# A change to a kernel

A Trainium2 kernel in raw Bass. Each change is traced through the code before it is run; then its result is given, and at the end why.

## The inputs

From the reference program:

~~~python
kernel_name = 'mk_gnn_preln_d1_gnn_r8_a946c1'
~~~

The reference program's inputs, by name, type and shape:

~~~text
x: float32 [12500, 256]
src: int32 [212500]
dst: int32 [212500]
L0_gnn_g0: float32 [256]
L0_gnn_b0: float32 [256]
L0_gnn_W1a: float32 [256, 256]
L0_gnn_b1a: float32 [256]
L0_gnn_g1: float32 [256]
L0_gnn_bt1: float32 [256]
L0_gnn_W1b: float32 [256, 256]
L0_gnn_b1b: float32 [256]
L0_gnn_W2a: float32 [256, 256]
L0_gnn_b2a: float32 [256]
L0_gnn_g2: float32 [256]
L0_gnn_bt2: float32 [256]
L0_gnn_W2b: float32 [256, 256]
L0_gnn_b2b: float32 [256]
~~~

## The kernel

This version passes the check below. Parts that the changes do not touch are left out, as marked.

~~~python
import math
from contextlib import ExitStack
import concourse.bass as bass
from concourse import mybir
P = 128
N = 12500
D = 256
E = 212500
KC = D // P
LN_EPS = 1e-5
BN_EPS = 1e-5
NB = (N + P - 1) // P
NPAD = NB * P
LAST = N - (NB - 1) * P
CH = 7
NCH = NB // CH
LB = NCH // 2
NPAIR = NB // 2
PB = 4
G = 8
GE = G * P
NG = (E + GE - 1) // GE
TAIL = E - (NG - 1) * GE
R = 4
RW = 272
DP = 260
NALL = NG * NB
NC_G = (NG + P - 1) // P
FAR = 1.0e6
PLAIN = 24
FIRST = PLAIN * GE
STEP = 64
STRIDE = GE + STEP
REACH = 95
WIN = STRIDE + 2 * REACH
SHIFTS = 8
NGR = 197
NODES_PER_GROUP = GE * N / E
FIRST_NODE = FIRST * N / E
NODE_TOL = 32
BASE_MAX = float(N - 100)
LEAST = [max(STEP * (g - PLAIN) + FIRST_NODE - NODE_TOL - REACH, g * NODES_PER_GROUP - P) for g in range(NGR)]
MOST = [LEAST[g] + 2 * NODE_TOL + 2 ** SHIFTS for g in range(NGR)]
BLOCK_END = [max(g for g in range(NGR) if LEAST[g] < P * (b + 1)) for b in range(NB)]
BLOCKS_AFTER = [[b for b in range(NB) if BLOCK_END[b] == g] for g in range(NGR)]
BLOCKS_REACHED = [min(NB, int(MOST[g] // P) + 2) for g in range(NGR)]
SLOT = [g % R if g < NGR else R - 2 + (g - NGR) % 2 for g in range(NG)]
SLOT_BEFORE = [max([h for h in range(g) if SLOT[h] == SLOT[g]], default=None) for g in range(NG)]
QUADS = NGR // R
PREP_GROUPS = [(max(PLAIN, c * P), min(NGR, (c + 1) * P)) for c in range(NC_G)]
PREP_STAGES = SHIFTS + 8
PREP_AT = [{i + 2: i for i in range(PREP_STAGES)}, {2 * i + 40: i for i in range(PREP_STAGES)}]
assert NB % (2 * CH) == 0 and TAIL < GE and NG < NC_G * P
assert E - N + FIRST_NODE + NODE_TOL <= NGR * GE and STEP + 2 * REACH < 2 ** SHIFTS
assert len(BLOCKS_AFTER[NGR - 1]) == 2 and max(len(x) for x in BLOCKS_AFTER[:NGR - 1]) == 1
assert max(PREP_AT[0]) < PLAIN - R and max(PREP_AT[1]) < P - R
F32 = mybir.dt.float32
I32 = mybir.dt.int32
ALU = mybir.AluOpType
ACT = mybir.ActivationFunctionType
def build(nc, x, src, dst, g0, b0, W1a, b1a, g1, bt1, W1b, b1b, W2a, b2a, g2, bt2, W2b, b2b, out):
    tables = [nc.dram_tensor(f"node_rows_{i}", (NPAD, D), F32, kind="Internal").ap() for i in range(2)]
    layers = [(W1a, b1a, g1, bt1, W1b, b1b), (W2a, b2a, g2, bt2, W2b, b2b)]
    ctx = ExitStack()
    with ctx:
        def sb(name, shape, dt=F32):
            return ctx.enter_context(nc.sbuf_tensor(name, shape, dt))
        def pb(name, shape):
            return ctx.enter_context(nc.psum_tensor(name, shape, F32))
        def sem(name):
            return ctx.enter_context(nc.semaphore(name))
        acc = sb("acc", [P, (NB + 1) * DP])
        rows = sb("rows", [P, R * G * RW])
        def ring_rows(i, width):
            at = i * NC_G * (GE + 1)
            return rows[:, at:at + NC_G * width].rearrange("p (c e) -> p c e", e=width)
        dst_full = ring_rows(0, GE + 1)
        dst_given = dst_full[:, :, 0:GE]
        node_steps, src_rows, src_above = [ring_rows(i, GE) for i in range(1, 4)]
        edge_ints = sb("edge_ints", [P, NC_G * GE], I32)
        src_int = edge_ints[:, :].rearrange("p (c e) -> p c e", e=GE)
        src_all = edge_ints[:, 0:NG * G]
        window_ints = sb("window_ints", [P, NC_G * (GE + 1)], I32)
        dst_int = window_ints[:, :].rearrange("p (c e) -> p c e", e=GE + 1)
        dst_all = sb("dst_all", [P, NG * G])
        work = sb("work", [P, 2 * NC_G * GE])
        dst_rows = work[:, 0:NC_G * GE].rearrange("p (c e) -> p c e", e=GE)
        edge_tmp = work[:, NC_G * GE:2 * NC_G * GE].rearrange("p (c e) -> p c e", e=GE)
        node_major = work[:, 0:2 * D].rearrange("p (u f) -> p u f", f=D)
        scaled = work[:, 2 * D:4 * D].rearrange("p (u f) -> p u f", f=D)
        feat_major = work[:, 4 * D:(4 + CH) * D].rearrange("p (u k f) -> p u k f", k=KC, f=P)
        pre_relu = work[:, (4 + CH) * D:(6 + CH) * D].rearrange("p (u f) -> p u f", f=D)
        WIN_DST, WIN_TMP = 6 * D, 6 * D + WIN + 1
        work_ints = work[:, :].bitcast(I32)
        win_dst = work_ints[:, WIN_DST:WIN_DST + WIN + 1]
        win_tmp = work_ints[:, WIN_TMP:WIN_TMP + WIN]
        win_src = window_ints[:, 0:WIN]
        group_dst = work[:, WIN_DST:WIN_DST + GE]
        group_tmp = work[:, WIN_TMP:WIN_TMP + GE]
        group_src = window_ints[:, :].bitcast(F32)[:, 0:GE]
        onehot = sb("onehot", [P, 2, G, P])
        iota_row = sb("iota_row", [P, P])
        part_col = sb("part_col", [P, 1])
        ident = sb("ident", [P, P])
        ones = sb("ones", [P, P])
        block_start = sb("block_start", [P, NB])
        block_starts_next = sb("block_starts_next", [P, NB - 1])
        group_no = sb("group_no", [P, NC_G])
        first_block = sb("first_block", [P, NC_G])
        first_lane = sb("first_lane", [P, NC_G])
        first_node = sb("first_node", [P, 1], I32)
        first_node_col = sb("first_node_col", [P, 1])
        window_ends = sb("window_ends", [P, NC_G, 2], I32)
        ends_above = sb("ends_above", [P, NC_G, 2])
        node_line = sb("node_line", [P, 5, NC_G])
        window_base = sb("window_base", [P, NC_G])
        offset_col = sb("offset_col", [P, 3])
        regular = sb("regular", [P, 1])
        self_scale = sb("self_scale", [P, NB])
        self_tmp = sb("self_tmp", [P, NB])
        checks = sb("checks", [P, 8])
        check_sum = sb("check_sum", [P, 8])
        faults = sb("faults", [P, 1])
        keep = sb("keep", [P, 1])
        fold_from = sb("fold_from", [P, 1])
        group_base = sb("group_base", [P, NC_G])
        in_first = sb("in_first", [P, NG])
        in_second = sb("in_second", [P, NG])
        group_col = sb("group_col", [1, NG], I32)
        is_general = sb("is_general", [1, 1], I32)
        w_a = [sb(f"w_a{i}", [P, KC, D]) for i in range(2)]
        w_b = [sb(f"w_b{i}", [P, KC, D]) for i in range(2)]
        vec = sb("vec", [P, 8, KC])
        bias_b = [sb(f"bias_b{i}", [P, D]) for i in range(2)]
        ln_stats = sb("ln_stats", [P, CH, 6])
        ln_mv = sb("ln_mv", [P, LB, CH, 2])
        ln_var = sb("ln_var", [P, LB, CH])
        ln_root = sb("ln_root", [P, LB, CH])
        ln_half = sb("ln_half", [P, CH])
        ln_scale = sb("ln_scale", [P, LB, CH])
        ln_bias = sb("ln_bias", [P, LB, CH])
        bn_stats = sb("bn_stats", [P, KC, NB * 6])
        bn_mv = sb("bn_mv", [P, KC, 2])
        bn_rstd = sb("bn_rstd", [P, KC])
        bn_scale = sb("bn_scale", [P, KC])
        bn_shift = sb("bn_shift", [P, KC])
        bn_var = sb("bn_var", [P, KC])
        bn_root = sb("bn_root", [P, KC])
        bn_half = sb("bn_half", [P, KC])
        diag = sb("diag", [P, 2, KC, P])
        affine_rows = sb("affine_rows", [P, 2, D])
        agg_ps = [pb(f"agg_ps{i}", [P, 512]) for i in range(2)]
        tr_ps = [pb(f"tr_ps{i}", [P, 512]) for i in range(2)]
        lane_ps = pb("lane_ps", [P, 512])
        mm_ps = [pb(f"mm_ps{i}", [P, 512]) for i in range(2)]
        set_ps = pb("set_ps", [P, 512])
        pair_ps = tr_ps + mm_ps
        x_loaded = [sem(f"x_loaded{i}") for i in range(LB)]
        edges_loaded = sem("edges_loaded")
        consts_loaded = sem("consts_loaded")
        pool_consts = sem("pool_consts")
        pool_setup = sem("pool_setup")
        setup_done = sem("setup_done")
        setup_products = sem("setup_products")
        walk_ready = sem("walk_ready")
        ln_step = sem("ln_step")
        newton_step = sem("newton_step")
        ln_measured = sem("ln_measured")
        ln_scaled = sem("ln_scaled")
        ln_rooted = sem("ln_rooted")
        bn_rooted = sem("bn_rooted")
        ln_ready = sem("ln_ready")
        h_ready = sem("h_ready")
        table_stored = sem("table_stored")
        src_transposed = sem("src_transposed")
        src_ready = sem("src_ready")
        src_plain = sem("src_plain")
        windows_loaded = sem("windows_loaded")
        windows_free = sem("windows_free")
        prep_step = sem("prep_step")
        prep_ready = sem("prep_ready")
        prep_products = sem("prep_products")
        self_ready = sem("self_ready")
        self_added = sem("self_added")
        slot_landed = [sem(f"slot_landed{i}") for i in range(R)]
        onehot_ready = sem("onehot_ready")
        groups_done = sem("groups_done")
        sums_added = sem("sums_added")
        pairs_placed = sem("pairs_placed")
        pairs_done = sem("pairs_done")
        pairs_added = sem("pairs_added")
        transposed = sem("transposed")
        pair_measured = sem("pair_measured")
        sum_scaled = sem("sum_scaled")
        sum_ready = sem("sum_ready")
        sum_transposed = sem("sum_transposed")
        sum_taken = sem("sum_taken")
        z_done = sem("z_done")
# ... lines 199 to 209 left out
        def block_of(b):
            return acc[:, bass.ds(b * DP, D)]
        def half_block(b, k):
            return acc[:, bass.ds(b * DP + k * P, P)]
        def chunk_of(c):
            return acc[:, c * (CH * DP):(c + 1) * (CH * DP)].rearrange("p (k f) -> p k f", f=DP)[:, :, 0:D]
        def dram_chunk(dram, c):
            return dram[c * (CH * P):(c + 1) * (CH * P), :].rearrange("(k p) f -> p k f", p=P)
        def short_chunk(dram, sbuf):
            first = (NCH - 1) * CH * P
            cut = first + (CH - 1) * P
            return ((dram[first:cut, :].rearrange("(k p) f -> p k f", p=P), sbuf[:, 0:CH - 1, :]),
                    (dram[cut:N, :], sbuf[0:LAST, CH - 1, :]))
        def x_slot(i):
            return rows[:, i * CH * D:(i + 1) * CH * D].rearrange("p (k f) -> p k f", f=D)
        def at(table, i):
            return table[0:1, bass.ds(i, 1)]
        def tile_of(slot, t, width):
            return rows[:, (slot * G + t) * RW:(slot * G + t) * RW + width]
        EDGE_PIECES = ((0, P), (P, 64), (P + 64, NG - 1 - P - 64), (NG - 1, 1))
        EDGE_DMAS = 2 * len(EDGE_PIECES) + 1 + 4
        LOW, REST, FULL = FIRST - REACH, P - PLAIN, NGR - 1 - P
        WINDOW_DMAS = (4, 4)
        CONST_DMAS = 6 + 8
        BN = 4
        POOL_LOADED = 4
        POOL_SETUP = 7
        SETUP_CHECKED = 19
        SETUP_LANES = SETUP_CHECKED + 3 + NC_G
        SETUP_FOLDED = SETUP_LANES + 4 + NC_G + 2
        PREP_ROUNDS = 5
        def landed(layer, g):
            before = layer * SLOT.count(SLOT[g]) + SLOT[0:g].count(SLOT[g])
            return (before + 1) * (16 * G)
        def edge_rows(of, at, step, n, width):
            return bass.AP(of.tensor, of.offset + at, [[step, n], [1, width]])
        block = ctx.enter_context(nc.Block())
        @block.sync
        def _(sp):
# ... lines 249 to 262 left out
            def store_rows(t, c, done, count):
                sp.wait_ge(done, count)
                sp.dma_start(dram_chunk(tables[t], c), chunk_of(c)).then_inc(table_stored, 16)
            for c in range(NCH):
                store_rows(0, c, h_ready, c + 1)
            for i, (wa, _, _, _, wb, bb) in enumerate(layers):
                sp.dma_start(w_a[i][:, :, :], wa.rearrange("(k p) f -> p k f", p=P)).then_inc(consts_loaded, 16)
                sp.dma_start(w_b[i][:, :, :], wb.rearrange("(k p) f -> p k f", p=P)).then_inc(consts_loaded, 16)
                sp.dma_start(bias_b[i][:, :], bb.partition_broadcast(P)).then_inc(consts_loaded, 16)
            for i, v in enumerate((g0, b0, b1a, g1, bt1, b2a, g2, bt2)):
                sp.dma_start(vec[:, i, :], v.rearrange("(k p) -> p k", p=P),
                             allow_slow_non_contiguous=True).then_inc(consts_loaded, 16)
            sp.wait_ge(walk_ready, 1)
            for of, to, width in ((dst, win_dst, WIN + 1), (src, win_src, WIN)):
                sp.dma_start(to[0:PLAIN, 0:width], edge_rows(of, 0, STRIDE, PLAIN, width)).then_inc(windows_loaded, 16)
                sp.dma_start(to[PLAIN:P, 0:width], edge_rows(of, LOW, STRIDE, REST, width)).then_inc(windows_loaded, 16)
            sp.wait_ge(windows_free, 1)
            for of, to, width in ((dst, win_dst, WIN + 1), (src, win_src, WIN)):
                at_row = LOW + REST * STRIDE
                sp.dma_start(to[0:FULL, 0:width], edge_rows(of, at_row, STRIDE, FULL, width)).then_inc(windows_loaded, 16)
                at_row += FULL * STRIDE
                sp.dma_start(to[FULL:FULL + 1, 0:E - at_row], edge_rows(of, at_row, STRIDE, 1, E - at_row)
                             ).then_inc(windows_loaded, 16)
            for c in range(NCH):
                store_rows(1, c, y_out, (c + 1) * CH)
            sp.wait_ge(groups_done, NG + NGR)
            def load_again(c):
                sp.dma_start(x_slot(c % 2), dram_chunk(x, c)).then_inc(x_again[c % 2], 16)
            load_again(0)
            load_again(1)
            for c in range(NCH):
                sp.wait_ge(y_out, NB + (c + 1) * CH)
                if c < NCH - 1:
                    sp.dma_start(dram_chunk(out, c), chunk_of(c)).then_inc(out_stored, 16)
                if c < NCH - 3:
                    load_again(c + 2)
                if c == NCH - 3:
                    for dram, sbuf in short_chunk(x, x_slot(1)):
                        sp.dma_start(sbuf, dram).then_inc(x_again[1], 16)
            for dram, sbuf in short_chunk(out, chunk_of(NCH - 1)):
                sp.dma_start(dram, sbuf).then_inc(out_stored, 16)
            sp.wait_ge(out_stored, 16 * (NCH + 1))
        @block.gpsimd
        def _(pool):
            pool.memset(dst_int[:, NC_G - 1, :], N)
            pool.memset(src_int[:, NC_G - 1, :], 0)
            pool.memset(window_ends[:, :, :], N)
            pool.memset(block_of(NB), 0.0)
            pool.memset(block_of(NB - 1), 0.0).then_inc(pool_consts, 1)
            pool.iota(iota_row[:, :], [[1, P]], base=0, channel_multiplier=0, allow_small_or_imprecise_dtypes=True)
            pool.iota(part_col[:, :], [[1, 1]], base=0, channel_multiplier=1, allow_small_or_imprecise_dtypes=True)
            pool.iota(block_start[:, :], [[P, NB]], base=0, channel_multiplier=0, allow_small_or_imprecise_dtypes=True)
            pool.iota(group_no[:, :], [[P, NC_G]], base=0, channel_multiplier=1, allow_small_or_imprecise_dtypes=True)
            pool.memset(checks[:, :], 0.0)
            pool.memset(ones[:, :], 1.0)
            pool.memset(acc[:, :].rearrange("p (b f) -> p b f", f=DP)[:, :, D:D + 1], 1.0).then_inc(pool_consts, 1)
            done = 0
            def setup(ins):
                nonlocal done
                ins.then_inc(pool_setup, 1)
                done += 1
            pool.wait_ge(pool_consts, 2)
            setup(pool.tensor_scalar(ident[:, :], iota_row[:, :], part_col[:, 0:1], None, ALU.is_equal))
            setup(pool.tensor_scalar(block_starts_next[:, :], block_start[:, 0:NB - 1], float(P), None, ALU.add))
            pool.wait_ge(edges_loaded, 16 * EDGE_DMAS)
            setup(pool.tensor_copy(dst_full, dst_int[:, :, :]))
            setup(pool.tensor_copy(src_rows, src_int[:, :, :]))
            assert done == POOL_LOADED
            pool.wait_ge(pool_setup, done)
            setup(pool.tensor_tensor(node_steps, dst_given, dst_full[:, :, 1:GE + 1], ALU.subtract))
            setup(pool.tensor_tensor(src_above, src_rows, dst_given, ALU.subtract))
            pool.wait_ge(pool_setup, done)
            setup(pool.tensor_tensor(dst_rows, node_steps, node_steps, ALU.mult))
            assert done == POOL_SETUP
            pool.wait_ge(setup_done, SETUP_FOLDED - 2)
            pool.wait_ge(src_ready, 1)
            pool.memset(rows[:, :].rearrange("p (t w) -> p t w", w=RW)[:, :, D:D + 1], 1.0).then_inc(pool_consts, 1)
            pool.wait_ge(pool_consts, 3)
            def gather(layer):
                pool.wait_ge(table_stored, 16 * NCH * (layer + 1))
                for g in range(NG):
                    slot, before = SLOT[g], SLOT_BEFORE[g]
                    if layer == 0 and g in (PLAIN, P):
                        pool.wait_ge(src_plain, 1 if g == PLAIN else 2)
                    if before is not None:
                        pool.wait_ge(groups_done, layer * NG + before + 1)
                        if before >= NGR:
                            pool.wait_ge(slot_landed[slot], landed(layer, before))
                    elif layer and slot >= R - 2:
                        pool.wait_ge(slot_landed[slot], landed(0, max(h for h in range(NG) if SLOT[h] == slot)))
                    for j in range(G):
                        pool.indirect_dma_start(
                            tile_of(slot, j, D), None, tables[layer][:, :],
                            bass.IndirectOffsetOnAxis(src_all[:, g * G + j:g * G + j + 1], 0)
                        ).then_inc(slot_landed[slot], 16)
            gather(0)
            gather(1)
            for slot in range(R - 2, R):
                pool.wait_ge(slot_landed[slot], landed(1, max(h for h in range(NG) if SLOT[h] == slot)))
        @block.tensor
        def _(pe):
            pe.sem_inc(y_done, CH)
            pe.sem_inc(sum_transposed, 2)
            pe.wait_ge(pool_setup, POOL_LOADED)
            def tiles_to_columns(rows_of):
                for c in range(NC_G):
                    for j in range(G):
                        bank = pair_ps[c * (G // 4) + j // 4]
                        mm = pe.transpose(bank[:, (j % 4) * P:(j % 4 + 1) * P], rows_of[:, c, j * P:(j + 1) * P], ident[:, :])
                return mm
            tiles_to_columns(src_rows).then_inc(src_transposed, 1)
            pe.wait_ge(setup_done, SETUP_CHECKED)
            pe.matmul(agg_ps[1][:, 0:8], ones[:, :], checks[:, :], start=True, stop=True).then_inc(setup_products, 1)
            pe.wait_ge(setup_done, SETUP_LANES)
            for c in range(NC_G):
                pe.matmul(agg_ps[0][:, c * P:(c + 1) * P], ones[:, :], diag[:, 0, c, :], start=(c == 0), stop=False,
                          skip_group_check=True)
            for c in range(NC_G):
                mm = pe.matmul(agg_ps[0][0:1, D + c * P:D + (c + 1) * P], first_block[:, c:c + 1], ident[:, :],
                               start=False, stop=(c == NC_G - 1), skip_group_check=True)
            mm.then_inc(setup_products, 1)
            pe.matmul(lane_ps[:, 0:P], ones[:, :], diag[:, 1, 0, :], start=True, stop=True).then_inc(setup_products, 1)
            pe.wait_ge(setup_done, SETUP_FOLDED)
            pe.wait_ge(src_ready, 1)
            tiles_to_columns(dst_rows).then_inc(setup_products, 1)
            def transpose_pair(q):
                pe.wait_ge(h_ready, (2 * q + 1) // CH + 1)
                if q >= PB:
                    pe.wait_ge(pair_measured, q - PB + 1)
                for u in range(2):
                    for k in range(KC):
                        at_col = (k * 2 + u) * P
                        mm = pe.transpose(pair_ps[q % PB][:, at_col:at_col + P], half_block(2 * q + u, k), ident[:, :])
                mm.then_inc(transposed, 1)
            def affine_to_rows():
                pe.wait_ge(bn_step, BN + 1)
                for v in range(2):
                    for k in range(KC):
                        mm = pe.matmul(set_ps[:, (v * KC + k) * P:(v * KC + k + 1) * P], ones[:, :], diag[:, v, k, :],
                                       start=(v + k == 0), stop=(v + k == KC), skip_group_check=True)
                mm.then_inc(setup_products, 1)
            def walk(layer):
                width = D + 1 if layer == 0 else D
                def sum_group(g):
                    pe.wait_ge(onehot_ready, layer * NGR + g + 1)
                    pe.wait_ge(slot_landed[g % R], landed(layer, g))
                    for t in range(G):
                        mm = pe.matmul(agg_ps[g % 2][:, 0:width], onehot[:, g % 2, t, :], tile_of(g % R, t, width),
                                       start=(t == 0), stop=(t == G - 1))
                    mm.then_inc(groups_done, 1)
                def prep_product(c, i):
                    pe.wait_ge(prep_ready, c * (PREP_ROUNDS + 1) + i + 1)
                    if i == 0:
                        pe.matmul(set_ps[:, 0:P], ones[:, :], diag[:, 0, c, :], start=True, stop=False, skip_group_check=True)
                        mm = pe.matmul(set_ps[0:1, P:2 * P], first_block[:, c:c + 1], ident[:, :], start=False, stop=True,
                                       skip_group_check=True)
                    else:
                        of = group_dst if i < 3 else group_src
                        for j in range(4):
                            first = ((i - 1) % 2 * 4 + j) * P
                            mm = pe.transpose(set_ps[:, j * P:(j + 1) * P], of[:, first:first + P], ident[:, :])
                    mm.then_inc(prep_products, 1)
                def transpose_sum(b, par):
                    pe.wait_ge(sum_taken, b + (layer * NB + 1))
                    for k in range(KC):
                        of = node_major[:, par, k * P:(k + 1) * P] if layer == 0 else half_block(b, k)
                        mm = pe.transpose(tr_ps[par][:, k * P:(k + 1) * P], of, ident[:, :])
                    mm.then_inc(sum_transposed, 1)
                def first_product(b, par):
                    pe.wait_ge(sum_taken, b + (layer * NB + 3))
                    pe.wait_ge(z_kept, b + (layer * NB + 1))
                    for o in range(KC):
                        for k in range(KC):
                            mm = pe.matmul(mm_ps[par][:, o * P:(o + 1) * P], w_a[layer][:, k, o * P:(o + 1) * P],
                                           feat_major[:, par, k, :], start=(o == 0 and k == 0),
                                           stop=(o == KC - 1 and k == KC - 1), skip_group_check=True)
                    mm.then_inc(z_done, 1)
                def sum_complete(b):
                    if layer == 0:
                        pe.wait_ge(sum_ready, b + 1)
                    else:
                        pe.wait_ge(sums_added, 2 * (layer * NGR + BLOCK_END[b] + 1))
                with pe.If(pe.value_load(is_general[0:1, 0:1], min_val=0, max_val=1) == 0):
                    for g in range(NGR + 2):
                        if g < NGR:
                            sum_group(g)
                        for c in range(NC_G if layer == 0 else 0):
                            i = PREP_AT[c].get(g, 0) - (PREP_STAGES - PREP_ROUNDS)
                            if i >= 0:
                                prep_product(c, i)
                        for b in BLOCKS_AFTER[g - 2] if g >= 2 else []:
                            first_product(b, b % 2)
                        for b in BLOCKS_AFTER[g - 1] if 1 <= g <= NGR else []:
                            sum_complete(b)
                            transpose_sum(b, b % 2)
                    pe.sem_inc(groups_done, NG - NGR)
                with pe.If(pe.value_load(is_general[0:1, 0:1], min_val=0, max_val=1) == 1):
                    def sum_pair(n, slot, j, count):
                        pe.wait_ge(pairs_added, n + 1)
                        pe.wait_ge(pairs_placed, n + 1)
                        pe.wait_ge(slot_landed[slot], count)
                        for t in range(G):
                            mm = pe.matmul(agg_ps[j][:, 0:width], onehot[:, j, t, :], tile_of(slot, t, width),
                                           start=(t == 0), stop=(t == G - 1))
                        mm.then_inc(pairs_done, 1)
                    with pe.Fori(0, QUADS) as q:
                        for slot in range(R):
                            with pe.Fori(0, NB // 2) as i:
                                for j in range(2):
                                    sum_pair(q * (R * NB) + i * 2 + (layer * NALL + slot * NB + j), slot, j,
                                             q * (16 * G) + landed(layer, slot))
                            pe.wait_ge(pairs_done, q * (R * NB) + (layer * NALL + (slot + 1) * NB))
                            pe.sem_inc(groups_done, 1)
                    for g in range(QUADS * R, NG):
                        with pe.Fori(0, NB // 2) as i:
                            for j in range(2):
                                sum_pair(i * 2 + (layer * NALL + g * NB + j), SLOT[g], j, landed(layer, g))
                        pe.wait_ge(pairs_done, layer * NALL + (g + 1) * NB)
                        pe.sem_inc(groups_done, 1)
                    pe.wait_ge(pairs_added, (layer + 1) * NALL + 2)
                    for b in range(NB):
                        if layer == 0:
                            pe.wait_ge(sum_ready, b + 1)
                        transpose_sum(b, b % 2)
                        first_product(b, b % 2)
            def second_product(layer):
                for b in range(NB):
                    m = layer * NB + b
                    pe.wait_ge(act_ready, m + 1)
                    pe.wait_ge(y_biased, m + 1)
                    for k in range(KC):
                        mm = pe.matmul(mm_ps[b % 2][:, 0:D], feat_major[:, b % CH, k, :], w_b[layer][:, k, :],
                                       start=(k == 0), stop=(k == KC - 1))
                    mm.then_inc(y_done, 1)
            pe.wait_ge(walk_ready, 1)
            for q in range(NPAIR):
                transpose_pair(q)
            pe.wait_ge(consts_loaded, 16 * CONST_DMAS)
            affine_to_rows()
            for layer in range(2):
                walk(layer)
                second_product(layer)
        @block.scalar
        def _(act):
            act.wait_ge(pool_consts, 1)
            act.dma_start(first_node[:, :], dst[FIRST:FIRST + 1].partition_broadcast(P)).then_inc(edges_loaded, 16)
            def ends_of(at, step, n, apart, count):
                return bass.AP(dst.tensor, dst.offset + at, [[step, n], [apart, count]])
            at_row = LOW + REST * STRIDE
            for to, of in ((window_ends[0:PLAIN, 0, :], ends_of(0, GE, PLAIN, GE - 1, 2)),
                           (window_ends[PLAIN:P, 0, :], ends_of(LOW, STRIDE, REST, WIN - 1, 2)),
                           (window_ends[0:FULL, 1, :], ends_of(at_row, STRIDE, FULL, WIN - 1, 2)),
                           (window_ends[FULL:FULL + 1, 1, 0:1], ends_of(at_row + FULL * STRIDE, STRIDE, 1, 1, 1))):
                act.dma_start(to, of, allow_slow_non_contiguous=True).then_inc(edges_loaded, 16)
            act.sem_inc(z_kept, 2)
            act.sem_inc(sum_taken, 2)
            def ln_root_of(i, k):
                act.wait_ge(ln_measured, i * LB + (k + 1))
                act.activation(ln_root[:, k, :], ln_var[:, k, :], ACT.Sqrt).then_inc(ln_rooted, 1)
            def normalize(i, k):
                act.wait_ge(ln_ready, i * LB + (k + 1))
                for u in range(CH):
                    b = i * (LB * CH) + (k * CH + u)
                    ins = act.activation(block_of(b), block_of(b), ACT.Relu,
                                         bias=ln_bias[:, k, u:u + 1], scale=ln_scale[:, k, u:u + 1])
                ins.then_inc(h_ready, 1)
            for i in range(2):
                for k in range(LB):
                    ln_root_of(i, k)
                    if k:
                        normalize(i, k - 1)
                normalize(i, LB - 1)
            def bn_root_of(which):
                act.wait_ge(bn_step, which * BN + (which > 0) + 2)
                act.activation(bn_root[:, :], bn_var[:, :], ACT.Sqrt).then_inc(bn_rooted, 1)
            act.wait_ge(src_transposed, 1)
            for c in range(NC_G):
                n = min(P, NG - c * P)
                to = src_all[:, c * P * G:(c * P + n) * G].rearrange("p (g j) -> p j g", j=G)
                for h in range(G // 4):
                    of = pair_ps[c * (G // 4) + h][:, :].rearrange("p (j g) -> p j g", g=P)
                    ins = act.copy(to[:, h * 4:h * 4 + 4, :], of[:, :, 0:n])
            ins.then_inc(src_ready, 1)
            act.wait_ge(consts_loaded, 16 * CONST_DMAS)
            bn_root_of(0)
            def add_self(layer):
                width = D + 1 if layer == 0 else D
                act.wait_ge(self_ready, 2)
                act.wait_ge(table_stored, 16 * NCH * (layer + 1))
                for b in range(NB):
                    if layer == 0:
                        act.wait_ge(transposed, b // 2 + 1)
                    to = acc[:, b * DP:b * DP + width]
                    act.activation(to, to, ACT.Identity, scale=self_scale[:, b:b + 1]).then_inc(self_added, 1)
            def dense(layer):
                bias_a = vec[:, 2 + 3 * layer, :]
                add_self(layer)
                def take_sum(b):
                    act.wait_ge(sum_transposed, layer * NB + b + 3)
                    act.copy(feat_major[:, b % 2, :, :].rearrange("p k f -> p (k f)"),
                             tr_ps[b % 2][:, 0:D]).then_inc(sum_taken, 1)
                def keep_z(b):
                    act.wait_ge(z_done, layer * NB + b + 1)
                    for k in range(KC):
                        ins = act.activation(half_block(b, k), mm_ps[b % 2][:, k * P:(k + 1) * P], ACT.Identity,
                                             bias=bias_a[:, k:k + 1])
                    ins.then_inc(z_kept, 1)
                for b in range(NB):
                    take_sum(b)
                    keep_z(b)
                bn_root_of(layer + 1)
                act.wait_ge(bn_step, (2 + layer) * BN + 1)
                for b in range(NB):
                    act.wait_ge(y_done, layer * NB + b + 1)
                    for k in range(KC):
                        ins = act.activation(feat_major[:, b % CH, k, :], half_block(b, k), ACT.Relu,
                                             bias=bn_shift[:, k:k + 1], scale=bn_scale[:, k:k + 1])
                    ins.then_inc(act_ready, 1)
            dense(0)
            dense(1)
        @block.vector
        def _(dve):
            dve.sem_inc(pairs_added, 2)
            dve.sem_inc(y_biased, 2)
            def inverse_root(stage, r, half, var, root, before, done):
                if stage == 0:
                    dve.reciprocal(r, root).then_inc(newton_step, 1)
                if stage == 1:
                    dve.wait_ge(newton_step, before + 1)
                    dve.scalar_tensor_tensor(half, var, -0.5, r, ALU.mult, ALU.mult).then_inc(newton_step, 1)
                if stage == 2:
                    dve.wait_ge(newton_step, before + 2)
                    dve.tensor_tensor(half, half, r, ALU.mult).then_inc(newton_step, 1)
                if stage == 3:
                    dve.wait_ge(newton_step, before + 3)
                    dve.scalar_tensor_tensor(r, half, 1.5, r, ALU.add, ALU.mult).then_inc(done, 1)
            def ln_measure(i, k):
                dve.wait_ge(x_loaded[k], i * (32 if k == LB - 1 else 16) + 16)
                for u in range(CH):
                    ins = dve.bn_stats(ln_stats[:, u, :], block_of(i * (LB * CH) + (k * CH + u)))
                    if k and u >= 1:
                        ln_finish(i, k - 1, u - 1)
                ins.then_inc(ln_step, 1)
# ... lines 606 to 611 left out
            def ln_finish(i, k, stage):
                if stage == 0:
                    dve.wait_ge(ln_rooted, i * LB + (k + 1))
                if stage < 4:
                    inverse_root(stage, ln_scale[:, k, :], ln_half[:, :], ln_var[:, k, :], ln_root[:, k, :],
                                 i * (3 * LB) + 3 * k, ln_scaled)
                if stage == 4:
                    dve.wait_ge(ln_scaled, i * LB + (k + 1))
                    dve.scalar_tensor_tensor(ln_bias[:, k, :], ln_mv[:, k, :, 0], -1.0, ln_scale[:, k, :],
                                             ALU.mult, ALU.mult).then_inc(ln_ready, 1)
# ... lines 622 to 627 left out
            def setup(ins):
                nonlocal done
                ins.then_inc(setup_done, 1)
                done += 1
# ... lines 632 to 638 left out
            setup(dve.tensor_scalar(offset_col[:, 1:2], first_node[:, :], -FIRST_NODE, None, ALU.add))
            setup(dve.tensor_scalar(node_line[:, 0, :], group_no[:, :], float(NG - 1), NODES_PER_GROUP, ALU.min, ALU.mult))
            dve.wait_ge(setup_done, done)
            setup(dve.scalar_tensor_tensor(edge_tmp[:, :, :], src_above, 0.0, node_steps, ALU.is_equal, ALU.mult))
# ... lines 643 to 648 left out
            dve.wait_ge(setup_done, done)
            setup(dve.scalar_tensor_tensor(window_base[:, :], node_line[:, 2, :], BASE_MAX, node_line[:, 1, :], ALU.min, ALU.max))
            setup(dve.tensor_scalar(checks[:, 7:8], offset_col[:, 2:3], float(NODE_TOL * NODE_TOL), None, ALU.is_gt))
            dve.wait_ge(setup_done, done)
# ... lines 653 to 655 left out
            setup(dve.tensor_scalar(checks[:, 1:3], ends_above[:, :, 0], 0.0, None, ALU.is_lt))
            setup(dve.tensor_scalar(checks[:, 3:5], ends_above[:, :, 1], float(2 ** SHIFTS - 1), None, ALU.is_gt))
            setup(dve.tensor_tensor(node_line[:, 3, :], ends_above[:, :, 1], ends_above[:, :, 0], ALU.subtract))
            dve.wait_ge(setup_done, done)
# ... lines 660 to 666 left out
            for c in range(NC_G):
                setup(dve.tensor_scalar(diag[:, 0, c, :], ident[:, :], first_lane[:, c:c + 1], None, ALU.mult))
            assert done == SETUP_LANES
            dve.tensor_scalar(is_general[:, :], faults[0:1, :], 0.5, None, ALU.is_gt)
# ... lines 671 to 692 left out
            for c in range(NC_G):
                n = min(P, NG - c * P)
                to = dst_all[:, c * P * G:(c * P + n) * G].rearrange("p (g j) -> p j g", j=G)
                for h in range(G // 4):
# ... lines 697 to 699 left out
            def measure(half, b):
                for k in range(KC):
                    ins = dve.bn_stats(bn_stats[:, k, bass.ds(b * 6, 6)], half(k))
                return ins
            def measure_pair(q):
                dve.wait_ge(transposed, q + 1)
                width = 2 * P if q < NPAIR - 1 else P + LAST
                measure(lambda k: pair_ps[q % PB][:, k * 2 * P:k * 2 * P + width], q).then_inc(pair_measured, 1)
# ... lines 708 to 726 left out
            def affine_rows_of_h():
                dve.wait_ge(consts_loaded, 16 * CONST_DMAS)
                dve.wait_ge(pair_measured, NPAIR)
                scale_and_shift(0, vec[:, 0, :], vec[:, 1, :])
                for v, column in enumerate((bn_scale, bn_shift)):
                    for k in range(KC):
                        ins = dve.tensor_scalar(diag[:, v, k, :], ident[:, :], column[:, k:k + 1], None, ALU.mult)
                ins.then_inc(bn_step, 1)
                dve.wait_ge(setup_products, 5)
                dve.tensor_copy(affine_rows[:, :, :].rearrange("p v f -> p (v f)"), set_ps[:, :]).then_inc(setup_done, 1)
                dve.wait_ge(setup_done, done + 1)
            def place(layer, g):
                dve.tensor_tensor(onehot[:, g % 2, :, :],
                                  dst_all[:, g * G:(g + 1) * G].unsqueeze(2).to_broadcast([P, G, P]),
                                  lane_ps[:, 0:P].unsqueeze(1).to_broadcast([P, G, P]),
                                  ALU.is_equal).then_inc(onehot_ready, 1)
            steps = 0
            def prep(c, stage):
                lo, hi = PREP_GROUPS[c]
                lanes = slice(lo - c * P, hi - c * P)
                def step(ins):
                    nonlocal steps
                    ins.then_inc(prep_step, 1)
                    steps += 1
                def after():
                    dve.wait_ge(prep_step, steps)
                def tiles_from_columns(to, h):
                    of = set_ps[:, :].rearrange("p (j g) -> p j g", g=P)[:, :, lanes]
                    return dve.tensor_copy(to[:, lo * G:hi * G].rearrange("p (g j) -> p j g", j=G)[:, h * 4:h * 4 + 4, :], of)
                if stage == 0:
                    dve.wait_ge(windows_loaded, 16 * sum(WINDOW_DMAS[0:c + 1]))
                    step(dve.tensor_scalar(win_tmp, win_dst[:, 0:WIN], window_base[:, c:c + 1], None, ALU.subtract))
                    after()
                    step(dve.scalar_tensor_tensor(win_src, win_src, float(2 ** SHIFTS), win_tmp, ALU.mult, ALU.add))
                    after()
                    step(dve.tensor_tensor(win_tmp, win_dst[:, 0:WIN], win_dst[:, 1:WIN + 1], ALU.is_equal))
                    after()
                    step(dve.tensor_tensor(win_src, win_src, win_tmp, ALU.mult))
                elif stage <= SHIFTS:
                    bit = stage - 1
                    by = 2 ** bit
# ... lines 768 to 775 left out
                    step(dve.tensor_tensor(kept[:, 0:WIN - by], kept[:, 0:WIN - by], moved[:, by:WIN], ALU.bitwise_or))
                elif stage == SHIFTS + 1:
                    tmp = win_tmp[:, 0:GE]
                    after()
                    step(dve.tensor_scalar(tmp, win_src[:, 0:GE], 2 ** SHIFTS - 1, None, ALU.bitwise_and))
                    after()
                    step(dve.tensor_scalar(group_dst, tmp, window_base[:, c:c + 1], None, ALU.add))
                    after()
                    step(dve.tensor_scalar(tmp, win_src[:, 0:GE], SHIFTS, None, ALU.logical_shift_right))
                    after()
                    step(dve.tensor_copy(group_src, tmp))
                elif stage == SHIFTS + 2:
                    after()
                    step(dve.tensor_scalar(group_tmp[:, 0:NB - 1], block_starts_next[:, :], group_dst[:, 0:1], 0.0,
# ... lines 790 to 794 left out
                    after()
                    step(dve.tensor_scalar(diag[:, 0, c, :], ident[:, :], first_lane[:, c:c + 1], None, ALU.mult))
                    step(dve.tensor_scalar(group_dst, group_dst, group_base[:, c:c + 1], None, ALU.subtract))
                    after()
# ... lines 799 to 801 left out
                else:
                    i = stage - (SHIFTS + 3)
                    dve.wait_ge(prep_products, c * PREP_ROUNDS + i + 1)
                    if i == 0:
                        dve.tensor_scalar(in_second[:, lo:hi], set_ps[:, lanes], part_col[:, 0:1], None, ALU.is_gt)
                        dve.tensor_scalar(in_first[:, lo:hi], set_ps[:, lanes], part_col[:, 0:1], None, ALU.is_le)
                        ins = dve.tensor_scalar(group_col[:, lo:hi], set_ps[0:1, P + lanes.start:P + lanes.stop], float(DP), None,
                                                ALU.mult)
                    elif i < 3:
# ... lines 811 to 820 left out
            def begin_walk(layer):
                with dve.If(dve.value_load(is_general[0:1, 0:1], min_val=0, max_val=1) == 0):
                    place(layer, 0)
                    place(layer, 1)
            def walk(layer):
                width = D + 1 if layer == 0 else D
                def add_group(g):
                    col = dve.value_load(at(group_col, g), min_val=0, max_val=(NB - 1) * DP)
                    dve.wait_ge(groups_done, layer * NG + g + 1)
                    dve.wait_ge(sums_added, 2 * (layer * NGR + g))
                    dve.wait_ge(self_added, layer * NB + BLOCKS_REACHED[g])
                    for of, lanes in ((col, in_first), (col + DP, in_second)):
                        to = acc[:, bass.ds(of, width)]
                        dve.scalar_tensor_tensor(to, agg_ps[g % 2][:, 0:width], lanes[:, g:g + 1], to,
                                                 ALU.mult, ALU.add).then_inc(sums_added, 1)
                def hand_over(b, par):
                    dve.wait_ge(sum_transposed, b + 1)
                    dve.tensor_tensor(scaled[:, par, :], block_of(b), affine_rows[:, 0, :], ALU.mult).then_inc(sum_scaled, 1)
                    dve.wait_ge(sum_scaled, b + 1)
                    dve.scalar_tensor_tensor(node_major[:, par, :], affine_rows[:, 1, :], acc[:, bass.ds(b * DP + D, 1)],
                                             scaled[:, par, :], ALU.mult, ALU.add).then_inc(sum_ready, 1)
                def measure_kept(b):
                    dve.wait_ge(z_kept, b + (layer * NB + 3))
                    return measure(lambda k: half_block(b, k), b)
                with dve.If(dve.value_load(is_general[0:1, 0:1], min_val=0, max_val=1) == 0):
                    for g in range(NGR + 4):
                        if g < NGR:
                            add_group(g)
                            if g + 2 < NGR:
                                place(layer, g + 2)
                            for c in range(NC_G if layer == 0 else 0):
                                if g in PREP_AT[c]:
                                    prep(c, PREP_AT[c][g])
                            if layer == 0:
                                for b in BLOCKS_AFTER[g]:
# ... lines 856 to 890 left out
            def dense(layer):
                dve.wait_ge(z_measured, layer + 1)
                scale_and_shift(layer + 1, vec[:, 3 + 3 * layer, :], vec[:, 4 + 3 * layer, :])
                for b in range(NB):
                    par, c, u = b % 2, b // CH, b % CH
                    if layer == 1 and u == 0:
                        dve.wait_ge(x_again[c % 2], 16 * (c // 2 + 1 + (c == NCH - 1)))
                    dve.wait_ge(y_done, layer * NB + b + 1 + CH)
                    dve.tensor_tensor(pre_relu[:, par, :], mm_ps[par][:, 0:D], bias_b[layer][:, :], ALU.add
                                      ).then_inc(y_biased, 1)
                    dve.wait_ge(y_biased, layer * NB + b + 3)
                    if layer == 0:
                        dve.tensor_scalar(block_of(b), pre_relu[:, par, :], 0.0, None, ALU.max).then_inc(y_out, 1)
                    else:
                        dve.scalar_tensor_tensor(block_of(b), pre_relu[:, par, :], 0.0, x_slot(c % 2)[:, u, :],
                                                 ALU.max, ALU.add).then_inc(y_out, 1)
            dve.wait_ge(walk_ready, 1)
            begin_walk(0)
# ... lines 909 to 916 left out
_INS = ["x", "src", "dst"] + [f"L0_gnn_{n}" for n in
                              ("g0", "b0", "W1a", "b1a", "g1", "bt1", "W1b", "b1b", "W2a", "b2a", "g2", "bt2", "W2b", "b2b")]
def kernel(**inputs):
# ... lines 920 to 924 left out
    for name in _INS:
        a = np.ascontiguousarray(inputs[name])
        arrays[f"in_{name}"] = a
        aps.append(nc.dram_tensor(f"in_{name}", a.shape, mybir.dt.from_np(a.dtype), kind="ExternalInput").ap())
    out = nc.dram_tensor("out_0", (N, D), F32, kind="ExternalOutput").ap()
# ... lines 930 to 933 left out
~~~

## The check

Each version is built for the chip and then run in the instruction-level simulator with its race detector on. The run must end, and the outputs must be finite and agree with the reference within bounds. A version can fail by a data race, a semaphore race, a deadlock, NaN or inf, wrong values, a read of memory that it has not written, or a refusal by the build. The simulator fills memory that was never written with NaN and refuses most reads of bytes that still belong to an earlier tile.

## Change 1, to the kernel above

~~~diff
--- before.py
+++ after.py
@@ -50,6 +50,8 @@
 PREP_GROUPS = [(max(PLAIN, c * P), min(NGR, (c + 1) * P)) for c in range(NC_G)]
 PREP_STAGES = SHIFTS + 8
 PREP_AT = [{i + 2: i for i in range(PREP_STAGES)}, {2 * i + 40: i for i in range(PREP_STAGES)}]
+SET_TAKEN = [0, 1] + [g for at in PREP_AT for g in range(min(h for h in at if at[h] > SHIFTS + 2), max(at) + 2)]
+FILL = 24
 assert NB % (2 * CH) == 0 and TAIL < GE and NG < NC_G * P
 assert E - N + FIRST_NODE + NODE_TOL <= NGR * GE and STEP + 2 * REACH < 2 ** SHIFTS
 assert len(BLOCKS_AFTER[NGR - 1]) == 2 and max(len(x) for x in BLOCKS_AFTER[:NGR - 1]) == 1
@@ -410,6 +412,9 @@
                         mm = pe.matmul(agg_ps[g % 2][:, 0:width], onehot[:, g % 2, t, :], tile_of(g % R, t, width),
                                        start=(t == 0), stop=(t == G - 1))
                     mm.then_inc(groups_done, 1)
+                def keep_clock():
+                    for _ in range(FILL):
+                        pe.matmul(set_ps[:, 0:D], ident[:, :], bias_b[layer][:, :], start=True, stop=True)
                 def prep_product(c, i):
                     pe.wait_ge(prep_ready, c * (PREP_ROUNDS + 1) + i + 1)
                     if i == 0:
@@ -446,6 +451,8 @@
                     for g in range(NGR + 2):
                         if g < NGR:
                             sum_group(g)
+                        if g < NGR - 1 and not (layer == 0 and g in SET_TAKEN):
+                            keep_clock()
                         for c in range(NC_G if layer == 0 else 0):
                             i = PREP_AT[c].get(g, 0) - (PREP_STAGES - PREP_ROUNDS)
                             if i >= 0:
~~~

### Trace

1. Hunks in order.
 - Hunk 1 adds host constants `SET_TAKEN` and `FILL = 24`.
 - Hunk 2 adds `keep_clock()`: 24 PE matmuls into `set_ps[:, 0:D]`, reading `ident` and `bias_b[layer]`, with no wait and no increment.
 - Hunk 3 calls it after `sum_group(g)` for g < 196 in the non-general branch, except in layer 0 when g is in `SET_TAKEN`.

2. Operands. `ident` is [128,128] F32 and `bias_b` is [128,256] F32, both in SBUF. The output is 256 fp32 columns, half a bank, in PSUM. `ident` is already used by earlier transposes. `bias_b[0]` and `bias_b[1]` arrive on `consts_loaded`, and PE executes `pe.wait_ge(consts_loaded, 16 * CONST_DMAS)` before any walk. CONST_DMAS = 6 + 8 covers both layers. Operands are legal and written.

3. Values of `SET_TAKEN`. PREP_STAGES is 16, so `PREP_AT[0]` maps g = i+2 and `PREP_AT[1]` maps g = 2i+40. Stages above SHIFTS+2 = 10 are 11..15. For c=0 these are g = 13..17, giving range(13, 19), that is 13..18. For c=1 they are g = 62, 64, ..., 70, giving range(62, 72), that is 62..71. The first layer-0 fills are at g = 2..12, then 19..61, then 72..195.

4. Does a fill damage the accumulation state of later products? Prep product 0 opens with `start=True`, then its row matmul uses columns P:2P with `start=False`. The Trainium skill's PSUM page says a first matmul clears the bank's bits over the quadrants written, so column bits left by fills are cleared before the second part. Transposes overwrite. No fill lies between the two matmuls. State is sound.

5. Initial read: DVE copies `set_ps` into `affine_rows`. `begin_walk(0)` issues place(0) and place(1), so those may precede the copy; the lines after it are left out. Fill 2 follows `pe.wait_ge(onehot_ready, 3)`. place(2) is issued by DVE inside walk at g=0, after the setup copy, provided the omitted calls put `affine_rows_of_h` before walk, as hand_over's use of `affine_rows` needs. Excluding 0 and 1 fits this.

6. Beginning of prep use. Fill 12 precedes PE product 0 at g=13 on the same engine, where matmuls complete in order. DVE reads only after `dve.wait_ge(prep_products, ...)`. The start is closed.

7. End of prep use, c=0. PE issues `prep_product(0, 4)` at g=17. DVE's matching stage is 15 at its g=17, waiting `prep_products` ≥ 5. The stage's body is partly left out, but `tiles_from_columns` reads `set_ps`, and product 4 can only be consumed after that wait. The DVE order at g=17 is add_group(17), `place(layer, g + 2)` = place(19), then `prep(c, PREP_AT[c][g])`. So the increment taking `onehot_ready` to 20 precedes the stage-15 read.

8. What orders PE fill 19 after that read? PE at 18 runs sum_group(18), which needs onehot 19 from DVE g=16. At 19, `sum_group(19)` needs onehot 20, step 7's earlier increment. `slot_landed[3]` concerns the gather, which waits `groups_done` for group 15 only. `src_plain` gates gather 24 and later. On PE the sixth `prep_ready` is first demanded by product (1,0), at g=62. None orders it.

9. Could a block handover close it? At PE g=18, `sum_complete` would wait on `sum_ready` if BLOCKS_AFTER[17] held a block. LEAST[g] for g < 24 is 60.235g − 128. Block 6 needs it below 896: g=16 gives 835.8 and g=17 gives 896, not below, so the end is 16. Block 7 needs below 1024: g=19 gives 1016.5, so the end is 19. BLOCKS_AFTER[17] and [18] are empty. `first_product(6)` at g=18 waits on `sum_taken` and `z_kept`, ACT chains fed by PE and hand_over(6) from DVE g=16. No path arises.

10. c=1 likewise: the last read is DVE g=70, after place(72). Fill 72 needs onehot 73, which place(72) supplies. For 24 ≤ g < 196, LEAST = 64g − 217.35, so block ends are the odd values 2b+5; BLOCKS_AFTER[70] is empty, and BLOCKS_AFTER[71] is handled after fill 72. The same hole.

11. Fill 20 waits on place(20), issued at DVE g=18 after the read, so it is ordered. Layer 1 runs no prep and no printed reader of `set_ps`, so its fills meet only PE's own earlier writes.

12. Weighing. In time, eight matmuls of group 19 separate the onehot wait from the fill, so an actual collision may be rare; yet no semaphore covers it. The PSUM page requires guarding by bank and quadrant. The forecast is an unordered PE write against the DVE read of `set_ps` at g=19, and again at g=72. Values and deadlock appear unaffected, as fills add no waits.

Verdict before the run: it fails with a data race (chance of passing: 22 in 100).

### Result

The version failed with a data race.

~~~text
PsumBankConflict: PSUM bank conflict (core 0): PE WRITE(set_ps) and the earlier DVE READ(set_ps) both use PSUM bank 7, partitions 0-31, and nothing orders them: the earlier instruction is DVE instruction #569 and engine PE is only synchronized with DVE instructions through #568.
Prior Instruction I-33183 : DVE TensorCopy wait:S[prep_products]>=5 out=[dt.int32@edge_ints_set+196:[[2048, 128], [1, 4], [8, 104]]] in=[dt.float32@set_ps_set+24:[[512, 128], [128, 4], [1, 104]]]  update:S[prep_ready]++1
Current Instruction I-11568 :  PE Matmult out=[dt.float32@set_ps_set:[[512, 128], [1, 256]]] in=[dt.float32@bias_b0_set:[[256, 128], [1, 256]], dt.float32@ident_set:[[128, 128], [1, 128]]] start_tensor_calc=True stop_tensor_calc=True tile_size=(128, 128) tile_position=(0, 0) 
~~~

## Trying a fix

Steps 7 and 8 found this: DVE #569, which waits `prep_products` >= 5 and reads `set_ps`, is stage 15 at g=17, while fill 19 knows DVE only through #568. Step 10's hole at g=72 is the same slip; `SET_TAKEN` must extend one group further for both rounds.

~~~diff
--- before.py
+++ after.py
@@ -51,5 +51,5 @@
 PREP_STAGES = SHIFTS + 8
 PREP_AT = [{i + 2: i for i in range(PREP_STAGES)}, {2 * i + 40: i for i in range(PREP_STAGES)}]
-SET_TAKEN = [0, 1] + [g for at in PREP_AT for g in range(min(h for h in at if at[h] > SHIFTS + 2), max(at) + 2)]
+SET_TAKEN = [0, 1] + [g for at in PREP_AT for g in range(min(h for h in at if at[h] > SHIFTS + 2), max(at) + 3)]
 FILL = 24
 assert NB % (2 * CH) == 0 and TAIL < GE and NG < NC_G * P
~~~

The excluded groups become 13..19 and 62..72. Fill 20 follows the wait for place(20), which DVE issues at g=18, after the read at g=17; fill 73 likewise follows place(73), issued at g=71, after the read at g=70. No wait is added, so no deadlock can arise. What remains is a reader of `set_ps` in left-out lines, which is unlikely, since fills 2..12 already ran. Chance of passing: 93 in 100.

The patched version passed the check.

The run confirms that the check passes with the wider exclusion; the patched version was not run on a chip. The patch cures the fault through waits that exist already. It gives up the 24 fills at g=19 and at g=72 of layer 0. No run showed the second round's race alone, since the failing run stopped at the first; that half rests on the recount of step 10. No other printed place needs mending.

## Why change 1 failed

The PSUM page of the Trainium skill gives the rule: accesses of two engines to one bank and quadrant need an order. Before the change, `pe.wait_ge(prep_ready, ...)` in `prep_product` protected `set_ps` during the walk; `keep_clock()` carries no such wait.

The failing order is harmful on a chip too: nothing arbitrates, an overlap raises `PSUM_COLLISION` and corrupts reads, and a late read could take fill products as gather indices.

The trace in hindsight. Steps 7 and 8 decided it, and they hold. The reader inferred in step 7 is confirmed by the message.

Step 12 is false in "Values and deadlock appear unaffected, as fills add no waits": the values half fails, because the raced copy writes `edge_ints`, the gather indices, and a fill before it would replace half of what it reads, since a fill writes 256 of the 512 columns. The deadlock half stands.

The second instance, fill 72 in step 10, recounts correctly. Step 9's block ends 16 and 19 recount. Its placement of hand_over(6) and step 5's setup order rest on left-out lines; the pass, with fills from g=2 still in place, supports the latter.

To carry over. When filler matmuls write a PSUM bank and quadrant that another engine reads, find a semaphore increment made by the last read or by a later compute instruction or drain of that engine, and check that a wait for it, direct or through other engines, comes before the next filler. A look-ahead such as `place(layer, g + 2)`, issued before the read in the same trip, shifts the safe trip by one.
